# A change to a kernel

A Trainium2 kernel in raw Bass. Each change is traced through the code before it is run; then its result is given, and at the end why.

## The inputs

From the reference program:

~~~python
kernel_name = 'mk_rec_standalone_d1_rec_r8_3bae86'
~~~

The reference program's inputs, by name, type and shape:

~~~text
r_dense_features: float32 [2048, 13]
r_sparse_features: int32 [2048, 26]
L0_rec_tables: float32 [26, 12500, 64]
L0_rec_W0: float32 [13, 512]
L0_rec_b0: float32 [512]
L0_rec_W1: float32 [512, 256]
L0_rec_b1: float32 [256]
L0_rec_W2: float32 [256, 64]
L0_rec_b2: float32 [64]
L0_rec_Wt: float32 [389, 256]
L0_rec_bt: float32 [256]
~~~

## The kernel

This version passes the check below.

~~~python
import concourse.bass as bass
from concourse import mybir
from contextlib import ExitStack
def bass_dlrm_forward(
    nc: bass.Bass,
    dense: bass.AP,
    sparse: bass.AP,
    tables: bass.AP,
    w0: bass.AP,
    b0: bass.AP,
    w1: bass.AP,
    b1: bass.AP,
    w2: bass.AP,
    b2: bass.AP,
    wt: bass.AP,
    bt: bass.AP,
    out: bass.AP,
):
    fp32 = mybir.dt.float32
    i32 = mybir.dt.int32
    u32 = mybir.dt.uint32
    ALU = mybir.AluOpType
    ACT = mybir.ActivationFunctionType
    P = 128
    B, ND = dense.shape
    F = sparse.shape[1]
    VOCAB, EMB = tables.shape[1], tables.shape[2]
    H0, H1, H2 = w0.shape[1], w1.shape[1], w2.shape[1]
    NO = wt.shape[1]
    US = 64
    NU = B // US
    NP = NU // 2
    UR = 4
    ROUNDS = NU // UR
    RS = UR * US
    NK = F // 2
    FP = 32
    SQ = P // FP
    NG = US // SQ
    HG = NG // 2
    NS = F // SQ + 1
    CHUNKS = [range(0, 8), range(8, 12), range(12, NK)]
    LAST = len(CHUNKS) - 1
    BANK = [0, 1, 0]
    BY_HAND = [4, 7, 10, 14, 17, 20, 23, 27, 30]
    LOADED = 32
    ROW = EMB * 4
    def col(t, g):
        return SQ * t + g - 2
    def first_slot(g):
        return 0 if col(0, g) > 0 else 1
    sparse_v = sparse.rearrange("(h s t) f -> s h t f", h=2, t=NP)
    out_v = out.rearrange("(m t) o -> m t o", t=NP)
    dense_v = dense.rearrange("(m t) d -> m t d", t=NP)
    tables_v = tables.rearrange("f v e -> (f v) e")
    tables_bytes = tables.rearrange("f v e -> (f v e)").bitcast(mybir.dt.uint8)
    ctx = ExitStack()
    with ctx:
        def sb(name, shape, dt=fp32):
            return ctx.enter_context(nc.sbuf_tensor(name, shape, dt))
        def pb(name, shape, dt=fp32):
            return ctx.enter_context(nc.psum_tensor(name, shape, dt))
        def sem(name):
            return ctx.enter_context(nc.semaphore(name))
        ident = sb("ident", [P, P])
        raw_idx = sb("raw_idx", [P, 2, NP, F], i32)
        wrap = sb("wrap", [P, NU, NK])
        capped = sb("capped", [P, NU, NK])
        wrapped = sb("wrapped", [P, NU, NK])
        field_base = sb("field_base", [P, 1, NK], i32)
        by_hand = sb("by_hand", [P, len(BY_HAND), EMB])
        hand_raw = sb("hand_raw", [NU, US, 2], i32)
        hand_wrap = sb("hand_wrap", [NU, US, 2])
        hand_capped = sb("hand_capped", [NU, US, 2])
        hand_wrapped = sb("hand_wrapped", [NU, US, 2])
        hand_row = sb("hand_row", [NU, US, 2])
        hand_off = sb("hand_off", [NU, 2 * US], u32)
        row_idx = sb("row_idx", [P, NU, NK], u32)
        emb = sb("emb", [P, UR, NK, EMB])
        embT = sb("embT", [P, 2, US, FP])
        gram = sb("gram", [P, 2, NS, P])
        x_sb = sb("x_sb", [P, NP, ND])
        xT = sb("xT", [ND, NP, P])
        w0_sb = sb("w0_sb", [ND, H0])
        w1_sb = sb("w1_sb", [P, H0 // P, H1])
        w2_sb = sb("w2_sb", [P, H1 // P, H2])
        b0_sb = sb("b0_sb", [P, H0 // P])
        b1_sb = sb("b1_sb", [P, H1 // P])
        b2_sb = sb("b2_sb", [H2, 1])
        wd_sb = sb("wd_sb", [H2 + 1, NO])
        w_tri = sb("w_tri", [FP, F - 1, NO])
        w_gram = sb("w_gram", [P, NS, NO])
        h0 = sb("h0", [P, H0 // P, RS])
        h1 = sb("h1", [P, H1 // P, RS])
        h2 = sb("h2", [H2 + 1, RS])
        out_sb = sb("out_sb", [P, 2, NO])
        rowsT_ps = [pb(f"rowsT_ps_{i}", [P, 4, 2, US]) for i in range(2)]
        gram_ps = pb("gram_ps", [P, NG, P])
        mlp_ps = [pb(f"mlp_ps{i}", [P, 512]) for i in range(2)]
        zeros_set = sem("zeros_set")
        ident_ready = sem("ident_ready")
        base_ready = sem("base_ready")
        idx_in = [sem("idx_in_first"), sem("idx_in_rest")]
        idx_step = sem("idx_step")
        idx_ready = sem("idx_ready")
        later_ready = sem("later_ready")
        hand_idx_in = sem("hand_idx_in")
        hand_idx_step = sem("hand_idx_step")
        hand_idx_ready = sem("hand_idx_ready")
        by_hand_in = [sem(f"by_hand_in_{i}") for i in range(len(BY_HAND))]
        tri_zeroed = sem("tri_zeroed")
        consts_set = sem("consts_set")
        x_in = sem("x_in")
        xT_in_psum = sem("xT_in_psum")
        xT_ready = sem("xT_ready")
        mlp_w_in = sem("mlp_w_in")
        tri_in = sem("tri_in")
        w_top_in = sem("w_top_in")
        rows_in = [[sem(f"rows_in_{j}_{c}") for c in range(len(CHUNKS))] for j in range(UR)]
        rowsT_in_psum = [sem(f"rowsT_in_psum_{c}") for c in range(len(CHUNKS))]
        embT_even = [sem(f"embT_even_{c}") for c in range(len(CHUNKS))]
        embT_odd = [sem(f"embT_odd_{c}") for c in range(len(CHUNKS))]
        gram_in_psum = sem("gram_in_psum")
        gram_evac_dve = sem("gram_evac_dve")
        gram_evac_act = sem("gram_evac_act")
        l0_in_psum = sem("l0_in_psum")
        l1_in_psum = sem("l1_in_psum")
        l2_in_psum = sem("l2_in_psum")
        h0_ready = sem("h0_ready")
        h1_ready = sem("h1_ready")
        h2_ready = sem("h2_ready")
        top_in_psum = [sem(f"top_in_psum_{q}") for q in range(2)]
        out_ready = [sem(f"out_ready_{q}") for q in range(2)]
        stored = [sem(f"stored_{q}") for q in range(2)]
        PARTS = [(0, UR), (UR, NU)]
        def tri_row(i):
            return H2 + i * (F - 1) - i * (i - 1) // 2
        def rowsT_evac(copy, c, odd, j):
            ks = CHUNKS[c]
            m = len(ks[odd::2])
            dst = embT[0:EMB, j % 2, :, 0:F].rearrange("p s (k x) -> p k x s", x=2)
            return copy(dst[:, ks.start + odd:ks.stop:2],
                        rowsT_ps[BANK[c]][odd * EMB:(odd + 1) * EMB, 0:m])
        BLOCKS = [(s, g) for s in range(SQ) for g in range(SQ)]
        DVE_BLOCKS, ACT_BLOCKS = BLOCKS[:8], BLOCKS[8:]
        def gram_evac(copy, blocks, j, half):
            q, c0, a0, a1 = j // 2, (j % 2) * US, half * HG, (half + 1) * HG
            for s, g in blocks:
                t0 = first_slot(g)
                src = s * (F - 1) + col(t0, g) - 1
                last = copy(
                    gram[FP * g:FP * (g + 1), q, t0:NS, c0 + a0 * SQ + s:c0 + a1 * SQ:SQ],
                    gram_ps[FP * s:FP * (s + 1), a0:a1, src:src + SQ * (NS - t0 - 1) + 1:SQ].rearrange("p a t -> p t a"))
            return last
        def wait_if_any(eng, semaphore, count):
            if not isinstance(count, int) or count > 0:
                eng.wait_ge(semaphore, count)
        block = ctx.enter_context(nc.Block())
        @block.sync
        def _(sp):
            sp.dma_start(raw_idx[0:US, :, 0:UR // 2, :], sparse_v[:, :, 0:UR // 2, :]).then_inc(idx_in[0], 16)
            for x in range(2):
                sp.dma_start(raw_idx[x * US:(x + 1) * US, :, UR // 2:NP, :], sparse_v[:, :, UR // 2:NP, :]).then_inc(
                    idx_in[1], 16)
            for h in range(2):
                sp.dma_start(hand_raw[h * NP:(h + 1) * NP, :, :], sparse_v[:, h, :, F - 2:F].rearrange(
                    "s t x -> t s x")).then_inc(hand_idx_in, 16)
            sp.dma_start(w1_sb[:, :, :], w1.rearrange("(c p) n -> p c n", p=P)).then_inc(mlp_w_in, 16)
            sp.dma_start(w2_sb[:, :, :], w2.rearrange("(c p) n -> p c n", p=P)).then_inc(mlp_w_in, 16)
            sp.dma_start(wd_sb[0:H2, :], wt[0:H2, :]).then_inc(w_top_in, 16)
            sp.dma_start(wd_sb[H2:H2 + 1, :], bt.rearrange("(a n) -> a n", a=1)).then_inc(w_top_in, 16)
            def fetch_rows(i, first, stop):
                n = BY_HAND[i]
                at = n % 2 * NP + n // 2
                for c0 in range(first, stop, LOADED):
                    _, offs = nc.values_load_multi_w_load_instructions(
                        hand_off[at:at + 1, c0:c0 + LOADED], engines=[sp.engine], min_val=0,
                        max_val=(F * VOCAB - 1) * ROW,
                        skip_runtime_bounds_check_because="DVE has clamped the rows to their tables")
                    for c, off in enumerate(offs, c0):
                        row = c % 2 * US + c // 2
                        sp.dma_start(by_hand[row:row + 1, i, :].bitcast(mybir.dt.uint8),
                                     tables_bytes[bass.ds(off, ROW)].rearrange("(a e) -> a e", a=1)
                                     ).then_inc(by_hand_in[i], 16)
            sp.wait_ge(hand_idx_ready, 1)
            fetch_rows(0, 0, 64)
            sp.wait_ge(tri_zeroed, 1)
            for i in range(F - 1):
                n = F - 1 - i
                sp.dma_start(w_tri[i:i + 1, i:F - 1, :],
                             wt[tri_row(i):tri_row(i) + n, :].rearrange("(a j) n -> a j n", a=1)).then_inc(tri_in, 16)
            sp.wait_ge(tri_in, 16 * (F - 1))
            for g in range(SQ):
                t0 = first_slot(g)
                sp.dma_start(w_gram[FP * g:FP * (g + 1), t0:NS, :],
                             w_tri[:, col(t0, g) - 1:F - 1:SQ, :]).then_inc(w_top_in, 16)
            fetch_rows(0, 64, P)
            for i in range(1, len(BY_HAND)):
                fetch_rows(i, 0, P)
            for q in range(2):
                sp.wait_ge(stored[q], 16 * ROUNDS)
        @block.gpsimd
        def _(pool):
            for x in range(2):
                nc.gpsimd.iota(field_base[x * US:(x + 1) * US, 0, :], pattern=[[2 * VOCAB, NK]],
                               base=x * VOCAB, channel_multiplier=0).then_inc(base_ready, 1)
            pool.wait_ge(base_ready, 2)
            pool.wait_ge(zeros_set, 1)
            nc.gpsimd.affine_select(out=ident[:, :], in_=ident[:, :], pattern=[[-1, P]], base=0,
                                    channel_multiplier=1, compare_op=ALU.not_equal, fill=1.0).then_inc(ident_ready, 1)
            def gather(r, j):
                wait_if_any(pool, rowsT_in_psum[LAST], r * UR + j + 1 - UR)
                if r == 1 and j == 0:
                    pool.wait_ge(later_ready, 1)
                nc.gpsimd.nop(nofuse=True)
                for c, ks in enumerate(CHUNKS):
                    if c == LAST and r * UR + j in BY_HAND:
                        continue
                    for k in ks:
                        nc.gpsimd.indirect_dma_start(
                            emb[:, j, k, :], None, tables_v[:, :],
                            bass.IndirectOffsetOnAxis(ap=row_idx[:, r * UR + j, k:k + 1], axis=0),
                        ).then_inc(rows_in[j][c], 16)
            pool.wait_ge(idx_ready, 1)
            for r in range(ROUNDS):
                for j in range(UR):
                    gather(r, j)
        @block.vector
        def _(dve):
            nc.vector.memset(ident[:, :], 0.0).then_inc(zeros_set, 1)
            nc.vector.memset(w_gram[:, 0, :], 0.0)
            steps = [0]
            for part, (u0, u1) in enumerate(PARTS):
                dve.wait_ge(idx_in[part], 32)
                halves = [(slice(x * US, (x + 1) * US),
                           raw_idx[x * US:(x + 1) * US, :, u0 // 2:u1 // 2, x:F:2].rearrange("s h t k -> s t h k"))
                          for x in range(2)]
                def by_unit(buf, rows):
                    return buf[rows, u0:u1, :].rearrange("s (t h) k -> s t h k", h=2)
                for rows, raw in halves:
                    nc.vector.tensor_scalar(by_unit(wrap, rows), raw, 0.0, float(VOCAB), ALU.is_lt, ALU.mult)
                    last = nc.vector.tensor_scalar(by_unit(capped, rows), raw, float(VOCAB - 1), None, ALU.min)
                last.then_inc(idx_step, 1)
                dve.wait_ge(idx_step, 2 * part + 1)
                nc.vector.tensor_tensor(wrapped[:, u0:u1, :], capped[:, u0:u1, :], wrap[:, u0:u1, :],
                                        ALU.add).then_inc(idx_step, 1)
                dve.wait_ge(idx_step, 2 * part + 2)
                if part == 0:
                    dve.wait_ge(base_ready, 2)
                dst = row_idx[:, u0:u1, :]
                nc.vector.scalar_tensor_tensor(
                    out=dst, in0=wrapped[:, u0:u1, :], scalar=0.0,
                    in1=field_base[:, :, :].to_broadcast([P, u1 - u0, NK]), op0=ALU.max,
                    op1=ALU.add).then_inc(idx_ready if part == 0 else later_ready, 1)
            dve.wait_ge(hand_idx_in, 32)
            nc.vector.tensor_scalar(hand_wrap[:, :, :], hand_raw[:, :, :], 0.0, float(VOCAB), ALU.is_lt, ALU.mult)
            nc.vector.tensor_scalar(hand_capped[:, :, :], hand_raw[:, :, :], float(VOCAB - 1), None,
                                    ALU.min).then_inc(hand_idx_step, 1)
            dve.wait_ge(hand_idx_step, 1)
            nc.vector.tensor_tensor(hand_wrapped[:, :, :], hand_capped[:, :, :], hand_wrap[:, :, :],
                                    ALU.add).then_inc(hand_idx_step, 1)
            dve.wait_ge(hand_idx_step, 2)
            for x in range(2):
                last = nc.vector.tensor_scalar(hand_row[:, :, x], hand_wrapped[:, :, x], 0.0,
                                               float((F - 2 + x) * VOCAB), ALU.max, ALU.add)
            last.then_inc(hand_idx_step, 1)
            dve.wait_ge(hand_idx_step, 3)
            nc.vector.tensor_scalar(hand_off[:, :], hand_row[:, :, :].rearrange("n s x -> n (s x)"), float(ROW),
                                    None, ALU.mult).then_inc(hand_idx_ready, 1)
            nc.vector.memset(embT[:, :, :, :], 0.0)
            nc.vector.memset(gram[:, :, 0, :], 0.0)
            nc.vector.memset(h2[H2:H2 + 1, :], 1.0).then_inc(consts_set, 1)
            nc.vector.memset(w_tri[:, :, :], 0.0).then_inc(tri_zeroed, 1)
            dve.wait_ge(consts_set, 1)
            def embT_evac(r, j):
                n = r * UR + j
                wait_if_any(dve, gram_in_psum, (n - 1) * 2)
                for c in range(len(CHUNKS)):
                    dve.wait_ge(rowsT_in_psum[c], n + 1)
                    rowsT_evac(nc.vector.tensor_copy, c, 0, j).then_inc(embT_even[c], 1)
            def gram_blocks(r, j):
                if j % 2 == 0:
                    wait_if_any(dve, top_in_psum[j // 2], r)
                for half in range(2):
                    dve.wait_ge(gram_in_psum, (r * UR + j) * 2 + half + 1)
                    gram_evac(nc.vector.tensor_copy, DVE_BLOCKS, j, half).then_inc(gram_evac_dve, 1)
            def out_evac(r, q):
                dve.wait_ge(top_in_psum[q], r + 1)
                wait_if_any(dve, stored[q], r * 16)
                nc.vector.tensor_copy(out_sb[:, q, :], mlp_ps[q][:, 0:NO]).then_inc(out_ready[q], 1)
            def vector_round(r, first=False):
                for j in range(UR):
                    embT_evac(r, j)
                    if j == 0 and not first:
                        out_evac(r - 1, 1)
                    if j == 3:
                        out_evac(r, 0)
                    gram_blocks(r, j)
            vector_round(0, first=True)
            for r in range(1, ROUNDS):
                vector_round(r)
            out_evac(ROUNDS - 1, 1)
        @block.scalar
        def _(act):
            act.dma_start(raw_idx[US:P, :, 0:UR // 2, :], sparse_v[:, :, 0:UR // 2, :]).then_inc(idx_in[0], 16)
            act.dma_start(x_sb[:, :, :], dense_v).then_inc(x_in, 16)
            act.dma_start(w0_sb[:, :], w0).then_inc(mlp_w_in, 16)
            with nc.allow_non_contiguous_dma(reason="bias columns"):
                act.dma_start(b0_sb[:, :], b0.rearrange("(c p) -> p c", p=P)).then_inc(mlp_w_in, 16)
                act.dma_start(b1_sb[:, :], b1.rearrange("(c p) -> p c", p=P)).then_inc(mlp_w_in, 16)
                act.dma_start(b2_sb[:, :], b2.rearrange("(p c) -> p c", c=1)).then_inc(mlp_w_in, 16)
            for i in range(4):
                act.wait_ge(xT_in_psum, i + 1)
                nc.scalar.copy(xT[:, 4 * i:4 * i + 4, :], rowsT_ps[i % 2][0:ND, :, :, :]).then_inc(xT_ready, 1)
            act.wait_ge(consts_set, 1)
            act.wait_ge(mlp_w_in, 96)
            def embT_evac(r, j):
                n = r * UR + j
                wait_if_any(act, gram_in_psum, (n - 1) * 2)
                for c in range(len(CHUNKS)):
                    if len(CHUNKS[c]) > 1:
                        act.wait_ge(rowsT_in_psum[c], n + 1)
                        rowsT_evac(nc.scalar.copy, c, 1, j).then_inc(embT_odd[c], 1)
            def gram_blocks(r, j):
                if j % 2 == 0:
                    wait_if_any(act, top_in_psum[j // 2], r)
                for half in range(2):
                    act.wait_ge(gram_in_psum, (r * UR + j) * 2 + half + 1)
                    gram_evac(nc.scalar.copy, ACT_BLOCKS, j, half).then_inc(gram_evac_act, 1)
            def l0_evac(r):
                for half in range(2):
                    act.wait_ge(l0_in_psum, r * 2 + half + 1)
                    for m in range(2):
                        c = 2 * half + m
                        last = nc.scalar.activation(h0[:, c, :], mlp_ps[half][:, m * RS:(m + 1) * RS], ACT.Relu,
                                                    bias=b0_sb[:, c:c + 1])
                last.then_inc(h0_ready, 1)
            def l1_evac(r):
                act.wait_ge(l1_in_psum, r + 1)
                for m in range(2):
                    last = nc.scalar.activation(h1[:, m, :], mlp_ps[0][:, m * RS:(m + 1) * RS], ACT.Relu,
                                                bias=b1_sb[:, m:m + 1])
                last.then_inc(h1_ready, 1)
            def l2_evac(r):
                act.wait_ge(l2_in_psum, r + 1)
                nc.scalar.activation(h2[0:H2, :], mlp_ps[1][0:H2, 0:RS], ACT.Relu,
                                     bias=b2_sb[:, 0:1]).then_inc(h2_ready, 1)
            def store(r, q):
                act.wait_ge(out_ready[q], r + 1)
                act.dma_start(out_v[:, bass.ds(r * 2 + q, 1), :], out_sb[:, q:q + 1, :]).then_inc(stored[q], 16)
            def scalar_round(r, first=False):
                embT_evac(r, 0)
                if not first:
                    store(r - 1, 0)
                gram_blocks(r, 0)
                embT_evac(r, 1)
                if not first:
                    store(r - 1, 1)
                l0_evac(r)
                gram_blocks(r, 1)
                l1_evac(r)
                embT_evac(r, 2)
                l2_evac(r)
                gram_blocks(r, 2)
                embT_evac(r, 3)
                gram_blocks(r, 3)
            scalar_round(0, first=True)
            for r in range(1, ROUNDS):
                scalar_round(r)
            store(ROUNDS - 1, 0)
            store(ROUNDS - 1, 1)
        @block.tensor
        def _(pe):
            pe.wait_ge(ident_ready, 1)
            pe.wait_ge(x_in, 16)
            for t in range(NP):
                i, u = t // 4, t % 4
                if u == 0 and i >= 2:
                    pe.wait_ge(xT_ready, i - 1)
                last = nc.tensor.transpose(rowsT_ps[i % 2][0:ND, u, :, :], x_sb[:, t, :], ident[:, :])
                if u == 3:
                    last.then_inc(xT_in_psum, 1)
            pe.wait_ge(xT_ready, 4)
            pe.wait_ge(mlp_w_in, 96)
            pe.wait_ge(consts_set, 1)
            def mlp_l0(r):
                for half in range(2):
                    wait_if_any(pe, out_ready[half], r)
                    nc.tensor.nop(nofuse=True)
                    for m in range(2):
                        c = 2 * half + m
                        last = nc.tensor.matmul(mlp_ps[half][:, m * RS:(m + 1) * RS], w0_sb[:, c * P:(c + 1) * P],
                                                xT[:, bass.ds(r * 2, 2), :], start=True, stop=True)
                    last.then_inc(l0_in_psum, 1)
            def mlp_l1(r):
                pe.wait_ge(h0_ready, r + 1)
                for m in range(2):
                    for c in range(H0 // P):
                        last = nc.tensor.matmul(mlp_ps[0][:, m * RS:(m + 1) * RS], w1_sb[:, c, m * P:(m + 1) * P],
                                                h0[:, c, :], start=(c == 0), stop=(c == H0 // P - 1))
                last.then_inc(l1_in_psum, 1)
            def mlp_l2(r):
                pe.wait_ge(h1_ready, r + 1)
                for c in range(H1 // P):
                    last = nc.tensor.matmul(mlp_ps[1][0:H2, 0:RS], w2_sb[:, c, :], h1[:, c, :],
                                            start=(c == 0), stop=(c == H1 // P - 1))
                last.then_inc(l2_in_psum, 1)
            def transposes(r, j, chunks=range(len(CHUNKS))):
                n = r * UR + j
                for c in chunks:
                    ks = CHUNKS[c]
                    own = c == LAST and n in BY_HAND
                    if own:
                        pe.wait_ge(by_hand_in[BY_HAND.index(n)], 16 * P)
                    else:
                        earlier = sum(m in BY_HAND for m in range(j, n, UR)) if c == LAST else 0
                        pe.wait_ge(rows_in[j][c], (r + 1 - earlier) * (16 * len(ks)))
                    if c == LAST:
                        pe.wait_ge(embT_even[0], n + 1)
                        pe.wait_ge(embT_odd[0], n + 1)
                    else:
                        wait_if_any(pe, embT_even[c], n)
                        wait_if_any(pe, embT_odd[c], n)
                        if c == 0:
                            wait_if_any(pe, embT_even[LAST], n)
                    if len(ks) == 1:
                        nc.tensor.nop(nofuse=True)
                    for k in ks[::2]:
                        m = min(2, ks.stop - k)
                        last = nc.tensor.transpose(rowsT_ps[BANK[c]][0:m * EMB, (k - ks.start) // 2, :, :],
                                                   by_hand[:, BY_HAND.index(n), :] if own else emb[:, j, k:k + m, :],
                                                   ident[:, :])
                    last.then_inc(rowsT_in_psum[c], 1)
            def gram_products(r, j):
                n = r * UR + j
                pe.wait_ge(embT_even[LAST], n + 1)
                pe.wait_ge(embT_odd[LAST - 1], n + 1)
                for half in range(2):
                    wait_if_any(pe, gram_evac_dve, (n - 1) * 2 + half + 1)
                    wait_if_any(pe, gram_evac_act, (n - 1) * 2 + half + 1)
                    for a in range(half * HG, (half + 1) * HG):
                        samples = embT[:, j % 2, a * SQ:(a + 1) * SQ, :]
                        last = nc.tensor.matmul(gram_ps[:, a, 0:SQ * (F - 1)], samples.rearrange("p s f -> p (s f)"),
                                                samples[:, :, 1:F], start=True, stop=True)
                    last.then_inc(gram_in_psum, 1)
            def top(r, q, slots=range(NS)):
                if slots.start == 0:
                    pe.wait_ge(h2_ready, r + 1)
                    nc.tensor.matmul(mlp_ps[q][:, 0:NO], h2[:, q * P:(q + 1) * P], wd_sb[:, :],
                                     start=True, stop=False)
                    pe.wait_ge(gram_evac_dve, (r * UR + 2 * q + 2) * 2)
                    pe.wait_ge(gram_evac_act, (r * UR + 2 * q + 2) * 2)
                for t in slots:
                    last = nc.tensor.matmul(mlp_ps[q][:, 0:NO], gram[:, q, t, :], w_gram[:, t, :],
                                            start=False, stop=(t == NS - 1))
                if slots.stop == NS:
                    last.then_inc(top_in_psum[q], 1)
            def tensor_round(r, first=False):
                transposes(r, 0)
                if not first:
                    top(r - 1, 1)
                gram_products(r, 0)
                transposes(r, 1)
                mlp_l0(r)
                gram_products(r, 1)
                mlp_l1(r)
                transposes(r, 2)
                mlp_l2(r)
                gram_products(r, 2)
                if first:
                    pe.wait_ge(w_top_in, 96)
                    pe.wait_ge(tri_zeroed, 1)
                if r == ROUNDS - 1:
                    top(r, 0)
                    transposes(r, 3)
                else:
                    transposes(r, 3, range(1))
                    top(r, 0, range(0, 3))
                    transposes(r, 3, range(1, 2))
                    top(r, 0, range(3, NS))
                    transposes(r, 3, range(2, 3))
                gram_products(r, 3)
            tensor_round(0, first=True)
            for r in range(1, ROUNDS):
                tensor_round(r)
            top(ROUNDS - 1, 1)
_INS = ['r_dense_features', 'r_sparse_features', 'L0_rec_tables', 'L0_rec_W0', 'L0_rec_b0', 'L0_rec_W1',
        'L0_rec_b1', 'L0_rec_W2', 'L0_rec_b2', 'L0_rec_Wt', 'L0_rec_bt']
_OUTS = [((2048, 256), 'float32')]
def kernel(**inputs):
    import numpy as _np
    import concourse.bacc as _bacc
    from concourse import mybir as _mybir
    from concourse.bass_utils import run_bass_kernel_spmd as _run
    nc = _bacc.Bacc("TRN2", target_bir_lowering=False, num_devices=1)
    arrays, args = {}, []
    for name in _INS:
        a = _np.ascontiguousarray(inputs[name])
        arrays[f"in_{name}_dram"] = a
        args.append(nc.dram_tensor(f"in_{name}_dram", a.shape, _mybir.dt.from_np(a.dtype), kind="ExternalInput").ap())
    for i, (shape, dtype) in enumerate(_OUTS):
        dt = _mybir.dt.from_np(_np.dtype(dtype))
        args.append(nc.dram_tensor(f"out_{i}_dram", shape, dt, kind="ExternalOutput").ap())
    bass_dlrm_forward(nc, *args)
    r = _run(nc, [arrays], core_ids=[0])
    got = tuple(r.results[0][f"out_{i}_dram"] for i in range(len(_OUTS)))
    return got[0]
~~~

## The check

Each version is built for the chip and then run in the instruction-level simulator with its race detector on. The run must end, and the outputs must be finite and agree with the reference within bounds. A version can fail by a data race, a semaphore race, a deadlock, NaN or inf, wrong values, a read of memory that it has not written, or a refusal by the build. The simulator fills memory that was never written with NaN and refuses most reads of bytes that still belong to an earlier tile.

## Change 1, to the kernel above

~~~diff
--- before.py
+++ after.py
@@ -45,6 +45,7 @@
     BY_HAND = [4, 7, 10, 14, 17, 20, 23, 27, 30]
     LOADED = 32
     ROW = EMB * 4
+    SPARE = [5, 4]
     def col(t, g):
         return SQ * t + g - 2
     def first_slot(g):
@@ -443,6 +444,10 @@
                         last = nc.tensor.matmul(gram_ps[:, a, 0:SQ * (F - 1)], samples.rearrange("p s f -> p (s f)"),
                                                 samples[:, :, 1:F], start=True, stop=True)
                     last.then_inc(gram_in_psum, 1)
+            def spare(n):
+                pe.wait_ge(out_ready[0], ROUNDS)
+                for _ in range(n):
+                    nc.tensor.matmul(mlp_ps[0][:, 0:NO], ident[:, :], w_gram[:, 0, :], start=True, stop=True)
             def top(r, q, slots=range(NS)):
                 if slots.start == 0:
                     pe.wait_ge(h2_ready, r + 1)
@@ -472,7 +477,9 @@
                     pe.wait_ge(tri_zeroed, 1)
                 if r == ROUNDS - 1:
                     top(r, 0)
-                    transposes(r, 3)
+                    transposes(r, 3, range(1))
+                    spare(SPARE[0])
+                    transposes(r, 3, range(1, len(CHUNKS)))
                 else:
                     transposes(r, 3, range(1))
                     top(r, 0, range(0, 3))
@@ -483,6 +490,7 @@
             tensor_round(0, first=True)
             for r in range(1, ROUNDS):
                 tensor_round(r)
+            spare(SPARE[1])
             top(ROUNDS - 1, 1)
 _INS = ['r_dense_features', 'r_sparse_features', 'L0_rec_tables', 'L0_rec_W0', 'L0_rec_b0', 'L0_rec_W1',
         'L0_rec_b1', 'L0_rec_W2', 'L0_rec_b2', 'L0_rec_Wt', 'L0_rec_bt']
~~~

### Trace

1. The hunks in order. Hunk 1 adds the Python list `SPARE = [5, 4]`. Hunk 2 adds `spare(n)` on the tensor queue: a wait `out_ready[0] >= ROUNDS`, then n matmuls writing `mlp_ps[0][:, 0:NO]` and reading `ident` and `w_gram[:, 0, :]`. Hunk 3, in the last round only, splits `transposes(r, 3)` into chunk 0, `spare(5)`, chunks 1 and 2. Hunk 4 places `spare(4)` after the last round, before `top(ROUNDS - 1, 1)`.

2. Sizes. B is 2048, so NU = 32, NP = 16, ROUNDS = 8, RS = 256. NO = 256 from the output shape. The spare output is 128 partitions by 256 fp32, 1 KiB within one 2 KiB bank. Stationary `ident` is [128,128]; moving `w_gram[:, 0, :]` is [128,256]. Both are fp32 in SBUF, contraction 128 on each side: legal.

3. Does the wait on `out_ready[0]` get met? `out_evac(r, 0)` increments it once per round, at j == 3, so its eighth increment comes in round 7. Only `out_ready[0]` copies increment it; value 8 is the final count, so no other increment can meet it. `mlp_l0(r)` already waits on the same semaphore from this queue.

4. Can that wait close a cycle? The vector queue in round 7, j = 3 runs `embT_evac(r, j)` before `if j == 3: out_evac(r, 0)`. There the loop is `for c in range(len(CHUNKS)): dve.wait_ge(rowsT_in_psum[c], n + 1)` with n = 7*4+3 = 31. It therefore needs `rowsT_in_psum[1] >= 32` and `rowsT_in_psum[2] >= 32` before reaching `out_evac(7, 0)`.

5. Who supplies those? `transposes(r, j, chunks)` increments `rowsT_in_psum[c]` once per unit and chunk. By the end of round 7's j = 2, each count is 31. The 32nd for chunk 0 is in `transposes(r, 3, range(1))`, ahead of `spare(5)`. The 32nd for chunks 1 and 2 is in `transposes(r, 3, range(1, len(CHUNKS)))`, behind it. The initial x transposes increment `xT_in_psum`, not these.

6. The machine's state then: the tensor queue stands at `pe.wait_ge(out_ready[0], 8)` with seven increments made (rounds 0 to 6). The vector queue evacuates chunk 0 of unit 31 and stands at `rowsT_in_psum[1] >= 32`, which is 31. The vector queue is strict FIFO and a wait blocks what follows it, so `out_evac(7, 0)` is not reached. On the tensor queue the Trainium skill's TensorE page allows only weight loads to be pulled ahead of in-flight matmuls; matmuls stay in program order, so chunk 1's transposes cannot pass the wait.

7. Could another queue release either? The scalar queue's `out_ready` use is a wait in `store`; it does not increment. Its `embT_evac(7, 3)` also waits for `rowsT_in_psum[1]`. Gpsimd and sync touch neither semaphore. `top(r, 0)` completing gives `top_in_psum[0] = 8`, but that meets only the first wait inside `out_evac`, not the wait before it. The cycle is closed.

8. Was the earlier form free of it? In the non-final rounds no `out_ready` wait sits between the chunks; the next one on this queue is `mlp_l0(r + 1)`, after all three. So the cycle comes solely from the new wait.

9. The other places. `spare(4)` in hunk 4 comes after `gram_products(7, 3)`, which waits for `embT_even[LAST] >= 32`; there the vector queue proceeds through `out_evac(7, 0)`, so that wait would close. Its write of `mlp_ps[0]` would follow the last evacuation of that bank, and `top(7, 1)` uses `mlp_ps[1]`, another tensor. `w_gram[:, 0, :]`: zeroed by the vector memset for the slots not loaded, then loaded by sync, and `pe.wait_ge(w_top_in, 96)` in round 0 precedes these reads. `ident` is covered by `ident_ready`. Bank conflict in the first spare: the wait would order it after the copy, had it been met.

10. Weighing. The tensor queue waits for the vector queue's round-7 copy, while the vector queue waits for chunk 1 behind that wait. It holds on every schedule, since both are fixed program orders. No race or wrong value precedes it. The forecast is a hang in the last round, before the final two output rows-groups are evacuated.

Verdict before the run: it deadlocks (chance of passing: 2 in 100).

### Result

The version deadlocked.

~~~text
DeadlockException: Deadlock detected!
simulate(): machine quiescent with 39 timeline(s) still parked — deadlock:
  core 0 I-3586: parked on SemWait { wait: SyncWait { sync_type: semaphore, id: 162, ant_name: Some("stored_0"), wait_mode: sem_ge_imm, wait_value: Some(128), wait_reg: None }, receive_overhead_ns: 0 }
  core 0 I-5748: parked on SemWait { wait: SyncWait { sync_type: semaphore, id: 141, ant_name: Some("rowsT_in_psum_1"), wait_mode: sem_ge_imm, wait_value: Some(32), wait_reg: None }, receive_overhead_ns: 7 }
  core 0 I-6638: parked on SemWait { wait: SyncWait { sync_type: semaphore, id: 141, ant_name: Some("rowsT_in_psum_1"), wait_mode: sem_ge_imm, wait_value: Some(32), wait_reg: None }, receive_overhead_ns: 8 }
[cut]
~~~

## Trying a fix

Steps 4 to 7 found this cycle: two timelines park on `rowsT_in_psum_1` at 32, behind `pe.wait_ge(out_ready[0], ROUNDS)`; `stored_0` at 128 is sync's final wait. The list is cut. A free bank would serve; `mlp_ps[1]` qualifies once `h2_ready` is 8, keeping both placements.

~~~diff
--- before.py
+++ after.py
@@ -446,7 +446,7 @@
                     last.then_inc(gram_in_psum, 1)
             def spare(n):
-                pe.wait_ge(out_ready[0], ROUNDS)
+                pe.wait_ge(h2_ready, ROUNDS)
                 for _ in range(n):
-                    nc.tensor.matmul(mlp_ps[0][:, 0:NO], ident[:, :], w_gram[:, 0, :], start=True, stop=True)
+                    nc.tensor.matmul(mlp_ps[1][:, 0:NO], ident[:, :], w_gram[:, 0, :], start=True, stop=True)
             def top(r, q, slots=range(NS)):
                 if slots.start == 0:
~~~

`top(7, 0)` already waits for `h2_ready` at 8 on this queue, so the new wait is met. The last read of `mlp_ps[1]` before the spares is `l2_evac(7)`, which that count covers; `top(7, 1)` then restarts the bank with `start=True`, and `out_evac(7, 1)` waits for it. `mlp_ps[0]` keeps its result for the copy. The remaining risk is an objection to overwritten, unread products, which looks small. Chance of passing: 95 in 100.

The patched version passed the check.

The pass confirms that the cycle is gone with both spare calls in place; it does not test `spare(4)` behind the old `out_ready[0]` wait, and the patched version was not run on a chip. It cures the fault. The new wait repeats one in `top(7, 0)`, so it orders nothing further; besides the wait, only the spare bank changes. The cause calls `stored_0` "sync's final wait"; `stored[1]` is waited for after it. No printed line shows the tensor queue's own wait; that it stands at `pe.wait_ge(out_ready[0], ROUNDS)` follows from the code.

## Why change 1 failed

A wait for a final count can be met only if the instruction that makes the last increment is reachable without work queued behind the wait. The eighth `out_ready[0]` increment fails this between the chunks. Before the change, the tensor queue issued all three chunks of unit 31 with no `out_ready` wait among them. A chip would hang too (not run): these are semaphore waits in fixed per-engine order, and the Trainium skill's page on debugging hangs lists an unsatisfiable set of waits as a cause.

The trace in hindsight. The forecast of a deadlock was right, and steps 4 to 7 decided it. The patched version does not show the `out_ready[0]` wait that step 9 expects `spare(4)` to pass: it keeps the call but waits there for `h2_ready`.

To carry over. When a wait is inserted between pieces of work on one queue, find the instruction whose increment completes the count waited for and list every wait ahead of that instruction on its own queue; if one needs work behind the new wait, directly or through another queue, the queues deadlock.
